# First raw-Bass version of the relational GNN layer with residual and layer norm: per-relation transform table, gather and one-hot segment sum, normalisation

A Trainium2 kernel in raw Bass, reviewed for correctness before it was run.

## The reference

~~~python
import numpy as np
import jax
import jax.numpy as jnp
def _softmax(x, axis=-1):
    return jax.nn.softmax(x, axis=axis)
def _gelu(x):
    return jax.nn.gelu(x, approximate=True)
def _silu(x):
    return jax.nn.silu(x)
def _sigmoid(x):
    return jax.nn.sigmoid(x)
def _layernorm(x, axis=-1, eps=1e-05):
    m = jnp.mean(x, axis=axis, keepdims=True)
    v = jnp.var(x, axis=axis, keepdims=True)
    return (x - m) / jnp.sqrt(v + eps)
def _scatter_add(tgt, idx, src, axis=0):
    return tgt.at[idx].add(src)
def _segment_sum(src, seg, n):
    return jax.ops.segment_sum(src, seg, n)
kernel_name = 'mk_gnn_resnorm_d1_gnn_r8_74b01e'
def setup_inputs(seed: int=0):
    np.random.seed(seed)
    _w = jnp.asarray
    def _rec_inputs():
        import jax
        import jax.numpy as jnp
        _gk = jax.random.key(seed)
        x = -8.776e-05 + 1 * jax.random.normal(jax.random.fold_in(_gk, 1), (6250, 256), jnp.float32)
        src = jax.random.randint(jax.random.fold_in(_gk, 2), (100000,), 0, 6250, jnp.int32)
        dst = jax.random.randint(jax.random.fold_in(_gk, 3), (100000,), 0, 6250, jnp.int32)
        _o = jnp.argsort(dst, stable=True)
        src = src[_o]
        dst = dst[_o]
        edge_type_16 = jax.random.randint(jax.random.fold_in(_gk, 12), (100000,), 0, 16, jnp.int32)
        edge_weight1 = jax.random.uniform(jax.random.fold_in(_gk, 13), (100000, 1), jnp.float32, 0.0, 0.999998)
        return (x, src, dst, edge_type_16, edge_weight1)
    x, src, dst, edge_type_16, edge_weight1 = _rec_inputs()
    def _L0_gnn_setup():
        import jax, jax.numpy as jnp
        import numpy as np
        N_NODES = 2500
        N_EDGES = 40000
        NUM_RELS = 16
        IN_FEAT = 256
        OUT_FEAT = 256
        key = jax.random.key(seed)
        k_h, k_w, k_n, k_s, k_d, k_r = jax.random.split(key, 6)
        h = jax.random.normal(k_h, (N_NODES, IN_FEAT), dtype=jnp.float32)
        weight = jax.random.normal(k_w, (NUM_RELS, IN_FEAT, OUT_FEAT), dtype=jnp.float32)
        norm = jax.random.uniform(k_n, (N_EDGES, 1), dtype=jnp.float32)
        src = jax.random.randint(k_s, (N_EDGES,), 0, N_NODES, dtype=jnp.int32)
        dst = jax.random.randint(k_d, (N_EDGES,), 0, N_NODES, dtype=jnp.int32)
        rel_type = jax.random.randint(k_r, (N_EDGES,), 0, NUM_RELS, dtype=jnp.int32)
        return {'h': h, 'weight': weight, 'norm': norm, 'src': src, 'dst': dst, 'rel_type': rel_type}
    _L0_gnn_all = _L0_gnn_setup()
    _L0_gnn_in = {k: v for k, v in _L0_gnn_all.items() if k in ('weight',)}
    del _L0_gnn_all
    return {'x': x, 'src': src, 'dst': dst, 'edge_type_16': edge_type_16, 'edge_weight1': edge_weight1, 'L0_gnn_weight': _L0_gnn_in['weight']}
def reference(x, src, dst, edge_type_16, edge_weight1, L0_gnn_weight):
    import jax
    import jax.numpy as jnp
    def _L0_gnn_ref(h, weight, norm, src, dst, rel_type):
        import jax, jax.numpy as jnp
        import numpy as np
        N_NODES = 2500
        N_EDGES = 40000
        NUM_RELS = 16
        IN_FEAT = 256
        OUT_FEAT = 256
        transformed = jnp.einsum('ni,rio->rno', h, weight)
        msg = transformed[rel_type, src] * norm
        out = jax.ops.segment_sum(msg, dst, num_segments=h.shape[0])
        return out
    x = _layernorm(x + _L0_gnn_ref(x, L0_gnn_weight, edge_weight1, src, dst, edge_type_16), axis=-1)
    return x
_drawn_inputs = setup_inputs
def setup_inputs(seed=0):
    import zlib
    import numpy as np
    out = dict(_drawn_inputs(seed))
    spreads = {}
    factors = {}
    for name, (base, spread) in spreads.items():
        noise = np.random.default_rng([zlib.crc32(name.encode()), seed]).standard_normal(out[name].shape)
        drawn = base * np.exp(spread * noise) if base else spread * noise
        out[name] = jnp.asarray(drawn.astype(out[name].dtype))
    for name, factor in factors.items():
        out[name] = (out[name] * factor).astype(out[name].dtype)
    return out
~~~

## The kernel

A first version; none has passed the check yet.

The kernel builds a DRAM table of every node transformed by all 16 relation weights, using float32r matmuls on high/low splits to keep near-fp32 accuracy. It then gathers one table row per edge, scales it by the edge weight, and sums the dst-sorted edges into a resident `acc` (preloaded with x) through one-hot matmuls over each group's tile range. A layer norm split between the Vector and Scalar engines finishes the rows. All ordering is by hand-placed semaphores, with `stage` and `w_split` reused for the second phase.

~~~python
import concourse.bass as bass
from concourse import mybir
from contextlib import ExitStack
P = 128
EPS = 1e-5
def resnorm_gnn(nc, x_rows, x_cols, weight, src_lanes, rel_lanes, dst_lanes, norm_lanes,
                dst_groups, out):
    f32, f32r, i32 = mybir.dt.float32, mybir.dt.float32r, mybir.dt.int32
    ALU, ACT, AX = mybir.AluOpType, mybir.ActivationFunctionType, mybir.AxisListType
    NODES, F = out.shape
    RELS = 2 * weight.shape[0]
    TILES = x_rows.shape[0] // P
    HALVES = F // P
    PAIRS = RELS // 2
    CHUNKS = src_lanes.shape[1]
    GROUP = 8
    HALF_GROUP = GROUP // 2
    GROUPS = CHUNKS // GROUP
    SLOTS = 2 * GROUP
    ROW = RELS * F
    LAST = NODES - (TILES - 1) * P
    assert TILES % 2 == 1 and GROUPS % 2 == 0
    table = nc.dram_tensor("table", [TILES * P * RELS, F], f32).ap()
    range_dram = nc.dram_tensor("range_dram", [GROUPS, 2], i32).ap()
    table_tiles = table.rearrange("(t p r) f -> t p (r f)", p=P, r=RELS)
    xc = x_cols.rearrange("(h p) n -> p h n", p=P)
    ctx = ExitStack()
    with ctx:
        def sb(name, shape, dt):
            return ctx.enter_context(nc.sbuf_tensor(name, shape, dt))
        def sem(name):
            return ctx.enter_context(nc.semaphore(name))
        stage = sb("stage", [P, 2, ROW], f32)
        w_raw = stage[:, :, :].rearrange("p a (k h n) -> p (a k) h n", h=HALVES, n=2 * F)
        rows = stage[:, :, :].rearrange("p a (s f) -> p (a s) f", f=F)
        w_split = sb("w_split", [P, 2, PAIRS, HALVES, 2 * F], f32r)
        msg = w_split[:, :, :, :, :].rearrange("p a k h (two f) -> p a (k h two) f", two=2)
        onehot = sb("onehot", [P, GROUP, P], f32r)
        x_raw = sb("x_raw", [P, 2, HALVES, P], f32)
        x_split = sb("x_split", [P, 2, 2, HALVES, P], f32r)
        acc = sb("acc", [P, TILES, F], f32)
        src_sb = sb("src_sb", [P, CHUNKS], i32)
        rel_sb = sb("rel_sb", [P, CHUNKS], i32)
        row_sb = sb("row_sb", [P, CHUNKS], i32)
        dst_sb = sb("dst_sb", [P, CHUNKS], i32)
        dst_f = sb("dst_f", [P, CHUNKS], f32)
        norm_sb = sb("norm_sb", [P, CHUNKS], f32)
        dst_rel = sb("dst_rel", [P, GROUP], f32)
        row_now = sb("row_now", [P, SLOTS], i32)
        lane = sb("lane", [P, P], f32)
        tile_base = sb("tile_base", [P, TILES], f32)
        dst_g = sb("dst_g", [GROUPS, GROUP * P], i32)
        span = sb("span", [GROUPS, 2], i32)
        span_tile = sb("span_tile", [GROUPS, 2], i32)
        ranges = sb("ranges", [1, 2 * GROUPS], i32)
        stats = sb("stats", [P, TILES, 6], f32)
        mean_var = sb("mean_var", [P, TILES, 2], f32)
        std = sb("std", [P, TILES], f32)
        rstd = sb("rstd", [P, TILES], f32)
        shift = sb("shift", [P, TILES], f32)
        eps = sb("eps", [P, 1], f32)
        bank = [ctx.enter_context(nc.psum_tensor(f"bank{k}", [P, 2 * F], f32)) for k in range(PAIRS)]
        w_in = [sem(f"w_in{k}") for k in range(PAIRS)]
        x_in = [sem("x_in0"), sem("x_in1")]
        w_hi_done, w_lo_done = sem("w_hi_done"), sem("w_lo_done")
        x_hi_done, x_lo_done = sem("x_hi_done"), sem("x_lo_done")
        bank_done = sem("bank_done")
        evac_act, evac_dve = sem("evac_act"), sem("evac_dve")
        stored = [sem("stored0"), sem("stored1")]
        edges_in, acc_in = sem("edges_in"), sem("acc_in")
        consts, span_done, span_out, ranges_in = sem("consts"), sem("span_done"), sem("span_out"), sem("ranges_in")
        rows_named, row_now_done = sem("rows_named"), sem("row_now_done")
        gathered = [sem(f"gathered{s}") for s in range(SLOTS)]
        hi_done, lo_done = sem("hi_done"), sem("lo_done")
        dst_rel_done = sem("dst_rel_done")
        onehot_first, onehot_more = sem("onehot_first"), sem("onehot_more")
        sum_first, sum_more = sem("sum_first"), sem("sum_more")
        acc_done, stats_done, std_done, rstd_done = sem("acc_done"), sem("stats_done"), sem("std_done"), sem("rstd_done")
        norm_dve, norm_act = sem("norm_dve"), sem("norm_act")
        out_done = sem("out_done")
        block = ctx.enter_context(nc.Block())
        def col(t, i, n=1):
            return t[:, bass.ds(i, n)]
        @block.sync
        def _(sp):
            def load_x(n, b):
                sp.dma_start(x_raw[:, b], xc[:, :, bass.ds(n * P, P)]).then_inc(x_in[b], 16)
            def store(n, b):
                sp.wait_ge(evac_act, (PAIRS // 2) * (n + 1))
                sp.wait_ge(evac_dve, (PAIRS // 2) * (n + 1))
                sp.dma_start(table_tiles[bass.ds(n, 1)].rearrange("a p n -> (a p) n"),
                             stage[:, b]).then_inc(stored[b], 16)
            load_x(0, 0)
            for k in range(PAIRS):
                sp.dma_start(w_raw[:, k].rearrange("p h n -> p (h n)"), weight[k]).then_inc(w_in[k], 16)
                if k == 0:
                    load_x(1, 1)
            sp.dma_start(acc[:, :, :], x_rows.rearrange("(t p) f -> p t f", p=P)).then_inc(acc_in, 16)
            sp.wait_ge(x_lo_done, 1)
            load_x(2, 0)
            store(0, 0)
            with sp.Fori(0, TILES // 2 - 1) as i:
                for b in (1, 0):
                    n = 2 * i + 2 - b
                    sp.wait_ge(x_lo_done, n + 1)
                    load_x(n + 2, b)
                    store(n, b)
            for n, b in ((TILES - 2, 1), (TILES - 1, 0)):
                store(n, b)
            sp.wait_ge(span_done, 4)
            sp.dma_start(range_dram[:, :], span_tile[:, :]).then_inc(span_out, 16)
            sp.wait_ge(span_out, 16)
            sp.dma_start(ranges[:, :], range_dram.rearrange("g two -> (g two)").rearrange("(a n) -> a n", a=1)).then_inc(ranges_in, 16)
            BATCH = 8
            for t0 in range(0, TILES - 1, BATCH):
                t1 = t0 + BATCH
                sp.wait_ge(norm_dve, (t1 + 1) // 2)
                sp.wait_ge(norm_act, t1 // 2)
                sp.dma_start(out[t0 * P:t1 * P, :].rearrange("(t p) f -> p t f", p=P),
                             acc[:, t0:t1, :]).then_inc(out_done, 16)
            sp.wait_ge(norm_dve, TILES // 2 + 1)
            sp.dma_start(out[(TILES - 1) * P:NODES, :], acc[0:LAST, TILES - 1, :]).then_inc(out_done, 16)
            sp.wait_ge(out_done, 16 * ((TILES - 1) // BATCH + 1))
        @block.gpsimd
        def _(pool):
            pool.iota(lane[:, :], pattern=[[1, P]], base=0, channel_multiplier=0,
                      allow_small_or_imprecise_dtypes=True).then_inc(consts, 1)
            pool.iota(tile_base[:, :], pattern=[[P, TILES]], base=0, channel_multiplier=0,
                      allow_small_or_imprecise_dtypes=True).then_inc(consts, 1)
            pool.memset(eps[:, :], EPS).then_inc(consts, 1)
            def gather(g, b, first):
                pool.wait_ge(row_now_done, g + 1)
                pool.wait_ge(stored[0], 16 * (TILES // 2 + 1))
                for j in range(GROUP):
                    s = b * GROUP + j
                    if not first and j % HALF_GROUP == 0:
                        pool.wait_ge(lo_done, GROUP * (g - 2) + j + HALF_GROUP)
                        pool.wait_ge(stored[0], 16 * (TILES // 2 + 1))
                    pool.indirect_dma_start(
                        out=rows[:, s, :], out_offset=None, in_=table[:, :],
                        in_offset=bass.IndirectOffsetOnAxis(ap=row_now[:, s:s + 1], axis=0),
                    ).then_inc(gathered[s], 16)
            pool.wait_ge(stored[0], 16 * (TILES // 2 + 1))
            pool.wait_ge(stored[1], 16 * (TILES // 2))
            gather(0, 0, True)
            gather(1, 1, True)
            with pool.Fori(1, GROUPS // 2) as i:
                gather(2 * i, 0, False)
                gather(2 * i + 1, 1, False)
        @block.scalar
        def _(act):
            for dst_t, src_t in ((src_sb, src_lanes), (rel_sb, rel_lanes), (dst_sb, dst_lanes), (norm_sb, norm_lanes)):
                act.dma_start(dst_t[:, :], src_t[:, :]).then_inc(edges_in, 16)
            act.dma_start(dst_g[:, :], dst_groups[:, :]).then_inc(edges_in, 16)
            for k in range(PAIRS):
                act.wait_ge(w_in[k], 16)
                nc.scalar.activation(w_split[:, 0, k], w_raw[:, k], ACT.Copy).then_inc(w_hi_done, 1)
            def evacuate(n, b, uses):
                if uses is not None:
                    act.wait_ge(stored[b], 16 * uses)
                for k in range(0, PAIRS, 2):
                    act.wait_ge(bank_done, PAIRS * n + k + 1)
                    nc.scalar.activation(stage[:, b, k * 2 * F:(k + 1) * 2 * F], bank[k][:, :],
                                         ACT.Copy).then_inc(evac_act, 1)
            act.wait_ge(w_lo_done, PAIRS)
            evacuate(0, 0, None)
            with act.Fori(0, TILES // 2) as i:
                evacuate(2 * i + 1, 1, i)
                evacuate(2 * i + 2, 0, i + 1)
            def name_rows(g, b):
                act.copy(row_now[:, b * GROUP:(b + 1) * GROUP], col(row_sb, g * GROUP, GROUP)).then_inc(row_now_done, 1)
            act.wait_ge(rows_named, 1)
            name_rows(0, 0)
            name_rows(1, 1)
            def scale(g, b, uses, more):
                act.wait_ge(onehot_first, g)
                for j in range(GROUP):
                    s = b * GROUP + j
                    act.wait_ge(gathered[s], 16 * (uses + 1))
                    nc.scalar.activation(msg[:, 0, s, :], rows[:, s, :], ACT.Copy,
                                         scale=col(norm_sb, g * GROUP + j)).then_inc(hi_done, 1)
                if more:
                    name_rows(g + 2, b)
            with act.Fori(0, GROUPS // 2 - 1) as i:
                scale(2 * i, 0, i, True)
                scale(2 * i + 1, 1, i, True)
            scale(GROUPS - 2, 0, GROUPS // 2 - 1, False)
            scale(GROUPS - 1, 1, GROUPS // 2 - 1, False)
            act.wait_ge(stats_done, 2 * TILES)
            nc.scalar.activation(std[:, :], mean_var[:, :, 1], ACT.Sqrt, bias=eps[:, 0:1]).then_inc(std_done, 1)
            act.wait_ge(rstd_done, 2)
            for t in range(1, TILES, 2):
                nc.scalar.activation(acc[:, t, :], acc[:, t, :], ACT.Identity, bias=shift[:, t:t + 1],
                                     scale=rstd[:, t:t + 1]).then_inc(norm_act, 1)
        @block.vector
        def _(dve):
            def split_x(n, b, uses):
                dve.wait_ge(x_in[b], 16 * (uses + 1))
                nc.vector.tensor_copy(x_split[:, b, 0], x_raw[:, b]).then_inc(x_hi_done, 1)
                dve.wait_ge(x_hi_done, n + 1)
                nc.vector.tensor_tensor(x_split[:, b, 1], x_raw[:, b], x_split[:, b, 0].bitcast(f32),
                                        ALU.subtract).then_inc(x_lo_done, 1)
            def evacuate(n, b, uses):
                if uses is not None:
                    dve.wait_ge(stored[b], 16 * uses)
                for k in range(1, PAIRS, 2):
                    dve.wait_ge(bank_done, PAIRS * n + k + 1)
                    nc.vector.tensor_copy(stage[:, b, k * 2 * F:(k + 1) * 2 * F],
                                          bank[k][:, :]).then_inc(evac_dve, 1)
            split_x(0, 0, 0)
            for k in range(PAIRS):
                dve.wait_ge(w_hi_done, k + 1)
                nc.vector.tensor_tensor(w_split[:, 1, k], w_raw[:, k], w_split[:, 0, k].bitcast(f32),
                                        ALU.subtract).then_inc(w_lo_done, 1)
            split_x(1, 1, 0)
            dve.wait_ge(w_lo_done, PAIRS)
            evacuate(0, 0, None)
            dve.wait_ge(edges_in, 16 * 5)
            nc.vector.scalar_tensor_tensor(out=row_sb[:, :], in0=src_sb[:, :], scalar=float(RELS),
                                           in1=rel_sb[:, :], op0=ALU.mult, op1=ALU.add).then_inc(rows_named, 1)
            nc.vector.tensor_copy(dst_f[:, :], dst_sb[:, :]).then_inc(consts, 1)
            nc.vector.tensor_reduce(span[:, 0:1], dst_g[:, :], AX.X, ALU.min).then_inc(span_done, 1)
            nc.vector.tensor_reduce(span[:, 1:2], dst_g[:, :], AX.X, ALU.max).then_inc(span_done, 1)
            dve.wait_ge(span_done, 2)
            nc.vector.tensor_single_scalar(span_tile[:, :], span[:, :], P.bit_length() - 1,
                                           ALU.arith_shift_right).then_inc(span_done, 2)
            with dve.Fori(0, TILES // 2 - 1) as i:
                for b in (1, 0):
                    n = 2 * i + 2 - b
                    dve.wait_ge(bank_done, PAIRS * n)
                    split_x(n + 1, 1 - b, i + 1)
                    evacuate(n, b, i + (1 - b))
            n = TILES - 2
            dve.wait_ge(bank_done, PAIRS * n)
            split_x(n + 1, 0, TILES // 2)
            evacuate(n, 1, TILES // 2 - 1)
            evacuate(n + 1, 0, TILES // 2)
            more = dve.alloc_register("dve_more")
            dve.reg_mov(more, 0)
            rel_count = dve.alloc_register("dve_rel_count")
            dve.reg_mov(rel_count, 0)
            def open_tile(g, t, opened):
                nc.vector.tensor_scalar(dst_rel[:, :], col(dst_f, g * GROUP, GROUP), col(tile_base, t),
                                        None, ALU.subtract).then_inc(dst_rel_done, 1)
                dve.reg_add(rel_count, rel_count, 1)
                dve.wait_ge(dst_rel_done, dve.snap(rel_count))
                nc.vector.tensor_tensor(onehot[:, :, :],
                                        lane[:, :].rearrange("p (a n) -> p a n", a=1).to_broadcast([P, GROUP, P]),
                                        dst_rel[:, :].rearrange("p (g a) -> p g a", a=1).to_broadcast([P, GROUP, P]),
                                        ALU.is_equal).then_inc(opened, 1)
            def add_tile(g, b, t):
                nc.vector.tensor_tensor(acc[:, bass.ds(t, 1), :].rearrange("p a f -> p (a f)"),
                                        acc[:, bass.ds(t, 1), :].rearrange("p a f -> p (a f)"),
                                        bank[b][:, 0:F], ALU.add).then_inc(acc_done, 1)
            def group(g, b):
                lo = dve.value_load(ranges[0:1, bass.ds(2 * g, 1)], min_val=0, max_val=TILES - 1)
                hi = dve.value_load(ranges[0:1, bass.ds(2 * g + 1, 1)], min_val=0, max_val=TILES - 1)
                open_tile(g, lo, onehot_first)
                for j in range(GROUP):
                    s = b * GROUP + j
                    dve.wait_ge(hi_done, GROUP * g + j + 1)
                    nc.vector.scalar_tensor_tensor(out=msg[:, 1, s, :], in0=rows[:, s, :],
                                                   scalar=col(norm_sb, g * GROUP + j),
                                                   in1=msg[:, 0, s, :].bitcast(f32),
                                                   op0=ALU.mult, op1=ALU.subtract).then_inc(lo_done, 1)
                dve.wait_ge(sum_first, g + 1)
                add_tile(g, b, lo)
                with dve.If(lo < hi):
                    with dve.Fori(lo + 1, hi + 1) as t:
                        open_tile(g, t, onehot_more)
                        dve.reg_add(more, more, 1)
                        dve.wait_ge(sum_more, dve.snap(more))
                        add_tile(g, b, t)
            dve.wait_ge(consts, 4)
            dve.wait_ge(acc_in, 16)
            dve.wait_ge(ranges_in, 16)
            with dve.Fori(0, GROUPS // 2) as i:
                group(2 * i, 0)
                group(2 * i + 1, 1)
            for t in range(TILES):
                nc.vector.bn_stats(stats[:, t, :], acc[:, t, :]).then_inc(stats_done, 1)
            dve.wait_ge(stats_done, TILES)
            for t in range(TILES):
                nc.vector.bn_aggr(mean_var[:, t, :], stats[:, t, :]).then_inc(stats_done, 1)
            dve.wait_ge(std_done, 1)
            nc.vector.reciprocal(rstd[:, :], std[:, :]).then_inc(rstd_done, 1)
            dve.wait_ge(rstd_done, 1)
            nc.vector.scalar_tensor_tensor(out=shift[:, :], in0=mean_var[:, :, 0], scalar=-1.0,
                                           in1=rstd[:, :], op0=ALU.mult, op1=ALU.mult).then_inc(rstd_done, 1)
            for t in range(0, TILES, 2):
                nc.vector.tensor_scalar(acc[:, t, :], acc[:, t, :], mean_var[:, t, 0:1], rstd[:, t:t + 1],
                                        ALU.subtract, ALU.mult).then_inc(norm_dve, 1)
        @block.tensor
        def _(pe):
            PARTS = ((0, 0), (0, 1), (1, 0))
            def transform(n, b, first):
                pe.wait_ge(x_lo_done, n + 1)
                for k in range(PAIRS):
                    if first:
                        pe.wait_ge(w_lo_done, k + 1)
                    else:
                        evac = evac_dve if k % 2 else evac_act
                        pe.wait_ge(evac, (PAIRS // 2) * (n - 1) + k // 2 + 1)
                    steps = [(a, c, h) for a, c in PARTS for h in range(HALVES)]
                    for m, (a, c, h) in enumerate(steps):
                        last = nc.tensor.matmul(bank[k][:, :], x_split[:, b, a, h], w_split[:, c, k, h],
                                                start=m == 0, stop=m == len(steps) - 1)
                    last.then_inc(bank_done, 1)
            transform(0, 0, True)
            with pe.Fori(0, TILES // 2) as i:
                transform(2 * i + 1, 1, False)
                transform(2 * i + 2, 0, False)
            more = pe.alloc_register("pe_more")
            pe.reg_mov(more, 0)
            def sum_chunk(b, j, last_inc):
                s = b * GROUP + j
                for a in range(2):
                    last = nc.tensor.matmul(bank[b][:, 0:F], onehot[:, j, :], msg[:, a, s, :],
                                            start=j == 0 and a == 0, stop=j == GROUP - 1 and a == 1)
                if j == GROUP - 1:
                    last.then_inc(last_inc, 1)
            def group(g, b):
                lo = pe.value_load(ranges[0:1, bass.ds(2 * g, 1)], min_val=0, max_val=TILES - 1)
                hi = pe.value_load(ranges[0:1, bass.ds(2 * g + 1, 1)], min_val=0, max_val=TILES - 1)
                pe.wait_ge(onehot_first, g + 1)
                for j in range(GROUP):
                    pe.wait_ge(lo_done, GROUP * g + j + 1)
                    sum_chunk(b, j, sum_first)
                with pe.If(lo < hi):
                    with pe.Fori(lo + 1, hi + 1):
                        pe.reg_add(more, more, 1)
                        pe.wait_ge(onehot_more, pe.snap(more))
                        for j in range(GROUP):
                            sum_chunk(b, j, sum_more)
            pe.wait_ge(evac_act, (PAIRS // 2) * TILES)
            pe.wait_ge(evac_dve, (PAIRS // 2) * TILES)
            pe.wait_ge(ranges_in, 16)
            with pe.Fori(0, GROUPS // 2) as i:
                group(2 * i, 0)
                group(2 * i + 1, 1)
def kernel(x, src, dst, edge_type_16, edge_weight1, L0_gnn_weight):
    import numpy as np
    import concourse.bacc as bacc
    from concourse.bass_utils import run_bass_kernel_spmd
    x, w = np.asarray(x), np.asarray(L0_gnn_weight)
    nodes, feats = x.shape
    rels = w.shape[0]
    edges = np.asarray(src).shape[0]
    tiles = -(-nodes // P)
    group = 8
    chunks = -(-edges // (P * 2 * group)) * 2 * group
    x_rows = np.concatenate([x, np.zeros((tiles * P - nodes, feats), x.dtype)])
    def padded(a, fill):
        a = np.asarray(a).reshape(-1)
        return np.concatenate([a, np.full(chunks * P - edges, fill, a.dtype)])
    def lanes(a):
        return np.ascontiguousarray(a.reshape(chunks, P).T)
    dst_flat = padded(dst, nodes - 1)
    arrays = {
        "x_rows": x_rows,
        "x_cols": np.ascontiguousarray(x_rows.T),
        "weight": np.ascontiguousarray(w.reshape(rels // 2, 2, feats // P, P, feats).transpose(0, 3, 2, 1, 4))
                    .reshape(rels // 2, P, -1),
        "src_lanes": lanes(padded(src, 0)),
        "rel_lanes": lanes(padded(edge_type_16, 0)),
        "dst_lanes": lanes(dst_flat),
        "norm_lanes": lanes(padded(edge_weight1, 0)),
        "dst_groups": dst_flat.reshape(chunks // group, group * P),
    }
    nc = bacc.Bacc("TRN2", target_bir_lowering=False, num_devices=1)
    args = [nc.dram_tensor(n, a.shape, mybir.dt.from_np(a.dtype), kind="ExternalInput").ap()
            for n, a in arrays.items()]
    out = nc.dram_tensor("out", (nodes, feats), mybir.dt.float32, kind="ExternalOutput").ap()
    resnorm_gnn(nc, *args, out)
    result = run_bass_kernel_spmd(nc, [arrays], core_ids=[0])
    return result.results[0]["out"]
~~~

## The check

The check is the build for the chip, then a run in the instruction-level simulator with its race detector on. The run must end, and the outputs must be finite and agree with the reference within bounds. The ways it can end:

A. it passes
B. a data race: two accesses to the same memory (SBUF, PSUM or DRAM) that nothing orders, a PSUM bank conflict among them
C. a semaphore race: a wait that different increments can meet, or an increment or clear that is not ordered with a wait and can change what the wait sees
D. deadlock or hang: instructions wait on each other for ever, whether the build finds the cycle, the simulator stops, or the run times out
E. NaN or inf turns up in an output or on the way
F. wrong values: finite, but they differ from the reference by more than the check allows
G. a read of memory that was never written or still holds another tile's data, or an access out of bounds
H. the build refuses the kernel: no space, an operand or instruction that the hardware rules do not allow, or a check of the builder such as low-precision accumulation
I. the chip stops the program with an error

## The review, before the run

Sizes: TILES=49, PAIRS=8, CHUNKS=784, GROUPS=98, LAST=106. SBUF use is about 181 KiB per partition. The eight `bank` tensors fill PSUM exactly.

**Transform phase**
- `x_raw[b]` is reloaded only after `sp.wait_ge(x_lo_done, n + 1)`. `x_in[0]` gets 25 loads, and the last wait is 16*25.
- `x_split[b]` is rewritten after `dve.wait_ge(bank_done, PAIRS * n)`, so transform n-1, its last reader, is done.
- Bank k is rewritten only after evac count `4*(n-1)+k//2+1`. The even/odd split between ACT and DVE matches.
- `stage[b]` is rewritten after `stored[b]` reaches 16*i or 16*(i+1), which is the previous store of that half. Totals are 25 and 24 stores, as Pool expects.
- The first evacuation over `w_raw` waits for `w_lo_done` 8 on both engines. DVE waits there even for its own reads.

**Edge phase**
- `rows` slots 0..15 lie in `stage[:,0]`. Pool waits for all stores, then for `lo_done` at `8*(g-2)+j+4` before reusing four slots.
- `row_now` is rewritten after all eight `gathered[s]` waits of its group. Each `gathered[s]` has one DMA in flight.
- `msg[:,0]` for group g waits `onehot_first >= g`. DVE raises that only after the sums of g-2 are waited for.
- `onehot` and `dst_rel` are single-buffered. The next `open_tile` follows a wait on `sum_first` or `sum_more`, so PE has finished.
- Bank 0/1 reuse: PE's next `start` waits for an `open_tile` increment that comes after `add_tile` in DVE order.
- The data-dependent counter `more` steps once per extra tile on both sides, and `rel_count` once per opened tile on DVE. No circular wait found.

**Semaphore totals**
- `consts` is 3 from Pool plus 1 from DVE and is waited at 4. `edges_in` is waited at its full 80.
- `stats_done` reaches 98, and `out_done` is 7 DMAs against a wait of 112. `norm_dve` reaches 25.
- `span_done` counts 1+1+2 against waits of 2 and 4. The increment by 2 is unusual, but the arithmetic holds.

**Layout and numerics**
- Row index src*16+rel stays below 2^24, so the fp32 paths are exact.
- Weight transpose, table view and lane layout agree. Padded edges carry norm 0 and dst 6249, which keeps the order sorted.
- The shift by 7 gives the tile number. Dropping only lo*lo keeps the error small.
- Padded rows are zero with variance eps, so they stay finite.

**Least trusted place: the hand-over of `acc` from the sums to the statistics**
`add_tile` does a read-modify-write of `acc[:, t]` and ends with `.then_inc(acc_done, 1)`. No engine ever waits on `acc_done`.

Between two `add_tile` calls this is covered. The next `open_tile` waits on `dst_rel_done`, raised by a later DVE instruction, so the earlier add has finished.

After the last group no such wait exists. Group 97 starts at edge 99328, whose dst is near 6208, so lo = hi = 48 and the `If` is skipped. The last instruction of the loop is `add_tile(97, 1, 48)`.

The code then runs `nc.vector.bn_stats(stats[:, t, :], acc[:, t, :])` for t = 0..48. The read at t=48 has no wait between it and that write. The first wait afterwards is `dve.wait_ge(stats_done, TILES)`, which comes after the read. Tiles 0..47 are covered by group 97's `dst_rel_done` wait.

The VectorE page of the Trainium skill says same-engine program order does not make a read-after-write safe without a semaphore or an intervening op. With 48 ops in between, silicon would probably return right values, but a detector that counts only semaphore edges sees an unordered pair.

The kernel treats such pairs strictly everywhere else. It waits on `x_hi_done`, `span_done`, `rstd_done`, and on `stats_done` before `bn_aggr`, where many ops also intervene. If the detector accepts program order on one engine, nothing else found here would fail.

Chances: A 30, B 50, C 4, D 4, E 1, F 3, G 2, H 5, I 1.

Forecast: B

## The result

The version failed with a data race.

~~~text
RaceCondition: Single-core race (core 0)
READ(acc) without proper synchronization with prior op WRITE(acc) which is DVE instruction #1529, but this READ is only synchronized with DVE instructions through #1528.
Prior Instruction I-1027 : DVE TensorTensor out=[dt.float32@acc_set:R[DVE_tmp_1032][[12544, 128], [1, 256]]] in=[dt.float32@acc_set:R[DVE_tmp_1032][[12544, 128], [1, 256]], dt.float32@bank1_set:[[512, 128], [1, 256]]] op=AluOpType.add  update:S[acc_done]++1
Current Instruction I-1120 : DVE BNStats out=[dt.float32@stats_set+288:[[294, 128], [1, 6]]] in=[dt.float32@acc_set+12288:[[12544, 128], [1, 256]]]  update:S[stats_done]++1
~~~

## The repair

A later version passed the same check. Against the failing version:

~~~diff
--- before.py
+++ after.py
@@ -71,6 +71,7 @@
         consts, span_done, span_out, ranges_in = sem("consts"), sem("span_done"), sem("span_out"), sem("ranges_in")
         rows_named, row_now_done = sem("rows_named"), sem("row_now_done")
         gathered = [sem(f"gathered{s}") for s in range(SLOTS)]
+        pool_passed = sem("pool_passed")
         hi_done, lo_done = sem("hi_done"), sem("lo_done")
         dst_rel_done = sem("dst_rel_done")
         onehot_first, onehot_more = sem("onehot_first"), sem("onehot_more")
@@ -130,12 +131,12 @@
             pool.memset(eps[:, :], EPS).then_inc(consts, 1)
             def gather(g, b, first):
                 pool.wait_ge(row_now_done, g + 1)
-                pool.wait_ge(stored[0], 16 * (TILES // 2 + 1))
+                pool.sem_inc(pool_passed, 1)
                 for j in range(GROUP):
                     s = b * GROUP + j
                     if not first and j % HALF_GROUP == 0:
                         pool.wait_ge(lo_done, GROUP * (g - 2) + j + HALF_GROUP)
-                        pool.wait_ge(stored[0], 16 * (TILES // 2 + 1))
+                        pool.sem_inc(pool_passed, 1)
                     pool.indirect_dma_start(
                         out=rows[:, s, :], out_offset=None, in_=table[:, :],
                         in_offset=bass.IndirectOffsetOnAxis(ap=row_now[:, s:s + 1], axis=0),
@@ -277,6 +278,7 @@
             with dve.Fori(0, GROUPS // 2) as i:
                 group(2 * i, 0)
                 group(2 * i + 1, 1)
+            dve.wait_ge(acc_done, dve.snap(more) + GROUPS)
             for t in range(TILES):
                 nc.vector.bn_stats(stats[:, t, :], acc[:, t, :]).then_inc(stats_done, 1)
             dve.wait_ge(stats_done, TILES)
~~~

## Which parts matter

Each of these was run through the same check:

- only the part of the repair at lines 74 to 74 (from `hi_done, lo_done = sem("hi_done"), sem("lo_done")`) of the failing version: failed with a data race, as before
- only the part of the repair at lines 280 to 280 (from `for t in range(TILES):`) of the failing version: passed the check

## Why

**Fault.** The last write of `acc` in the edge phase is not ordered with the first phase that reads all of `acc`. `add_tile` writes a tile of `acc` and raises `acc_done`. In the failing version no engine ever waits on `acc_done`. After the group loop the Vector engine goes straight into

`nc.vector.bn_stats(stats[:, t, :], acc[:, t, :]).then_inc(stats_done, 1)`

The first wait after the loop is `dve.wait_ge(stats_done, TILES)`, which stands after all these reads.

**Reading the message.** The read is at `acc_set+12288`, and 12288 / 256 = 48. The output is at `stats_set+288`, and 288 / 6 = 48. So the flagged instruction is the `bn_stats` for t = 48. The prior write adds from `bank1_set`, so it is an `add_tile` of a group with b = 1.

The last group is g = 97, with b = 1. Its first edge is 97 * 1024 = 99328. The edges are sorted over 6250 nodes, about 16 to a node, so that edge has a dst near 6208. Tile 48 begins at node 6144. Hence lo = hi = 48, the `If` is skipped, and `add_tile(97, 1, 48)` is the last Vector instruction before the statistics.

**Why "through #1528".** The last low-part product of group 97 raises `lo_done` to 784. The Tensor engine waits for that value, sums, and raises `sum_first` to 98. The Vector engine waits for 98 before the add. So everything up to the instruction before the add is known to be complete, but the add itself is not.

The number also fits a count of executed Vector instructions:
- Before the groups there are 98 for the x splits, 8 for the weights, 196 for evacuation and 5 for indices and spans, 307 in all.
- The groups give 98 * 11 = 1078.
- If each of the 48 tile boundaries falls inside one group, the extra tiles give 48 * 3 = 144.
- 307 + 1078 + 144 = 1529.

How the tool numbers instructions and the exact count of extra tiles are not printed, so this is agreement rather than proof.

**Why only t = 48.** The earlier tiles were last written before group 97 was opened. Group 97's wait on `dst_rel_done`, and then the `sum_first` chain, cover those writes.

**Repair.** The line that removes the fault is

`dve.wait_ge(acc_done, dve.snap(more) + GROUPS)`

`more` counts the extra tiles at run time, and each group adds once for `lo`. The target therefore equals the total number of `acc_done` increments, including the last. The wait names the completion of the write itself, so it is a real ordering and not a way of quieting the check. The run with only this part passed.

**The rest of the diff.** Declaring `pool_passed` alone failed as before. The two replacements of `pool.wait_ge(stored[0], 16 * (TILES // 2 + 1))` by `pool.sem_inc(pool_passed, 1)` were not run alone. They are not needed, because the passing run of the single wait left the old waits in place.

Those old waits ask for a value already awaited before `gather(0, 0, True)`, and nothing lowers that semaphore. Nothing waits on `pool_passed` in the lines shown. What the replacements were for is not settled.

## On a chip

Harm on a chip is unlikely here: the Trainium skill's VectorE page measures stale same-engine reads when nothing stands between two Vector ops, and says that one intervening op removes them, and the code has 48 `bn_stats` between the write and the flagged read. That page's measurements cover other instruction pairs, and no chip run of this kernel is shown, so this is an inference; the checker objects to the missing order.

## The review in hindsight

The review named the fault and chose the right letter. The deciding step was finding a semaphore that is raised but has no wait: "No engine ever waits on `acc_done`." It then asked which later instruction covers each `add_tile`, and saw that inside the loop the next `open_tile` does, while the last group has no successor.

It also worked out the data: group 97 lies wholly in tile 48, so the final add is `add_tile(97, 1, 48)` and the exposed read is the one at t = 48. The tool's offsets of 12288 and 288 confirm the exposed read, and `bank1_set` with the overlap on tile 48 fits that add.

Its remark that 48 intervening ops would probably save the silicon, while a detector that counts semaphore edges would object, kept the chip question apart from the check. Comparing with the kernel's own waits on `x_hi_done`, `span_done` and `rstd_done` was a reasonable hint at which rule applies, though waits in a kernel that has not passed do not show what the detector demands. No real flaw in the argument shows.

## What to carry to other kernels

In hand-synchronised code, list every semaphore that is incremented and look for one that nothing waits on; then find what else, if anything, orders that write with its readers. Check the exit of a loop separately, because a write that the next trip's waits cover has no next trip after the last one. Program order on one engine did not satisfy this check even with 48 instructions in between. When the number of writes depends on data, build the wait's target from the same run-time counter.
